# A change to a kernel

A Trainium2 kernel in Tile. Each change is traced through the code before it is run; then its result is given, and at the end why.

## The inputs

From the reference program:

~~~python
kernel_name = 'mk_sandwich_d1_jaxref_r2_a8ec8b'
~~~

The reference program's inputs, by name, type and shape:

~~~text
L0_attn_x: float32 [8, 2048, 512]
L0_attn_Wq: float32 [512, 512]
L0_attn_bq: float32 [512]
L0_attn_Wk: float32 [512, 512]
L0_attn_bk: float32 [512]
L0_attn_Wv: float32 [512, 512]
L0_attn_bv: float32 [512]
L0_attn_Wo: float32 [512, 512]
L0_attn_bo: float32 [512]
L0_ffn_attn_mask: bool [2048, 2048]
L0_ffn_Wg: float32 [512, 16]
L0_ffn_Wq: float32 [16, 512, 64]
L0_ffn_bq: float32 [16, 64]
L0_ffn_Wkv: float32 [16, 512, 128]
L0_ffn_bkv: float32 [16, 128]
L0_ffn_Wo: float32 [16, 64, 512]
L0_ffn_bo: float32 [512]
L0_ffn_ln_g: float32 [512]
L0_ffn_ln_b: float32 [512]
~~~

## The kernel

This version passes the check below.

~~~python
from contextlib import ExitStack
import concourse.bass as bass
import concourse.tile as tile
from concourse import mybir
from concourse._compat import with_exitstack
from concourse.masks import make_identity
F32 = mybir.dt.float32
BF16 = mybir.dt.bfloat16
AF = mybir.ActivationFunctionType
ALU = mybir.AluOpType
AX = mybir.AxisListType
ET = mybir.EngineType
PSUM = bass.MemoryType.PSUM
DRAM = bass.MemoryType.DRAM
EPS = 1e-5
FAR = -(2.0**100)
@with_exitstack
def head_attention_norms(
    ctx: ExitStack,
    tc: tile.TileContext,
    x: bass.AP,
    wqT: bass.AP,
    bq: bass.AP,
    wkT: bass.AP,
    bk: bass.AP,
    wvT: bass.AP,
    bv: bass.AP,
    woT: bass.AP,
    bo: bass.AP,
    ln_g: bass.AP,
    ln_b: bass.AP,
    out: bass.AP,
):
    nc = tc.nc
    NB, S, E = x.shape
    P = 128
    H, D = 16, 32
    assert NB // H == 0, "experts that take tokens"
    EC = E // P
    Q4 = 4
    UT = 512
    UPB = S // UT
    NU = NB * UPB
    NT = Q4 * NU
    SCALE = 1.0 / D**0.5
    const = ctx.enter_context(tc.tile_pool(name="const", bufs=1))
    xpool = ctx.enter_context(tc.tile_pool(name="xpool", bufs=5))
    pool2 = ctx.enter_context(tc.tile_pool(name="pool2", bufs=2))
    epool = ctx.enter_context(tc.tile_pool(name="epool", bufs=2))
    dpool = ctx.enter_context(tc.tile_pool(name="dpool", bufs=4))
    small = ctx.enter_context(tc.tile_pool(name="small", bufs=8))
    dram = ctx.enter_context(tc.tile_pool(name="dram", bufs=2, space=DRAM))
    ps_sc = ctx.enter_context(tc.tile_pool(name="ps_sc", bufs=2, space=PSUM))
    ps_pj = ctx.enter_context(tc.tile_pool(name="ps_pj", bufs=5, space=PSUM))
    ps_av = ctx.enter_context(tc.tile_pool(name="ps_av", bufs=1, space=PSUM))
    ident = const.tile([P, P], F32, name="ident")
    nhalf = const.tile([P, 1], F32, name="nhalf")
    sel = const.tile([P, P // 2, 2], BF16, name="sel")
    far = const.tile([P, 2 * P, 2], BF16, name="far")
    kx = const.tile([P, Q4, H, P], F32, name="kx")
    ex = const.tile([P, H, Q4, 32], F32, name="ex")
    bo3 = const.tile([P, E], BF16, name="bo3")
    ones = const.tile([P, P], BF16, name="ones")
    def make_masks():
        eye = ident[0:2, 0:2].unsqueeze(1)
        nc.vector.memset(sel, 0.0)
        nc.vector.memset(far, 0.0)
        nc.vector.tensor_copy(sel[0:2], eye.to_broadcast([2, P // 2, 2]))
        nc.vector.tensor_scalar(far[0:2], eye.to_broadcast([2, 2 * P, 2]), -1.0, -FAR, ALU.add, ALU.mult)
    weights, row_const, head_bias = {}, {}, {}
    def load_weight(name, src, parts=1):
        w = const.tile([P, EC, E], F32, name="w" + name)
        n = E // parts
        for i in range(parts):
            f = slice(n * i, n * i + n)
            nc.sync.dma_start(w[:, :, f], src.rearrange("(ec p) f -> p ec f", p=P)[:, :, f])
        weights[name] = w
    def load_head_bias(name, b):
        t = const.tile([P, Q4], F32, name="b" + name)
        with nc.allow_non_contiguous_dma(reason="head biases, once"):
            nc.gpsimd.dma_start(t, b.rearrange("(a p) -> p a", p=P))
        head_bias[name] = t
    def load_row(name, b):
        t = const.tile([P, E], F32, name="r" + name)
        nc.sync.dma_start(t, b.unsqueeze(0).to_broadcast([P, E]))
        row_const[name] = t
    def moments(t, name):
        st = small.tile([P, 6], F32, tag="st", name=f"st_{name}")
        mv = small.tile([P, 2], F32, tag="mv", name=f"mv_{name}")
        nc.vector.bn_stats(st, t)
        nc.vector.bn_aggr(mv, st)
        return mv
    def rsqrt(v, name, mul, add):
        rs = small.tile([P, 1], F32, tag="rs", name=f"rs_{name}")
        nc.gpsimd.tensor_scalar(rs, v, mul, add, ALU.mult, ALU.add)
        nc.gpsimd.tensor_tensor(rs, rs, nhalf, ALU.pow)
        return rs
    def centre_output():
        for i in range(Q4 + 1):
            t = weights["o"][:, i, :] if i < Q4 else row_const["o"]
            mv = moments(t, f"wo{i}")
            nc.vector.tensor_scalar(t, t, mv[:, 0:1], None, ALU.subtract)
        left = epool.tile([P, E], F32, tag="vn", name="left")
        part = epool.tile([P, E], BF16, tag="e", name="part")
        nc.vector.memset(ones, 0.0)
        nc.vector.memset(ones[0:3], 1.0)
        nc.vector.memset(bo3, 0.0)
        nc.vector.tensor_copy(left[0:1], row_const["o"][0:1])
        for i in range(3):
            nc.vector.tensor_copy(part[0:1], left[0:1])
            nc.sync.dma_start(bo3[i : i + 1, :], part[0:1])
            if i < 2:
                nc.vector.tensor_tensor(left[0:1], left[0:1], part[0:1], ALU.subtract)
    xs, xrs, xT = {}, {}, {}
    def load_x(t):
        if t < NT:
            xs[t] = xpool.tile([P, E], F32, tag="x", name=f"x_{t}")
            n, s = divmod(P * t, S)
            nc.sync.dma_start(xs[t], x[n, s : s + P, :])
    def stat_x(t):
        if t < NT:
            mv = moments(xs[t], f"x{t}")
            xrs[t] = mv, rsqrt(mv[:, 1:2], f"x{t}", 1.0, EPS)
    def norm_x(t):
        if t < NT:
            mv, rs = xrs.pop(t)
            nc.vector.tensor_scalar(xs[t], xs[t], mv[:, 0:1], rs, ALU.subtract, ALU.mult)
    def turn_x(t):
        if t < NT:
            u, J = divmod(t, Q4)
            if J == 0:
                xT[u] = pool2.tile([P, EC, UT], F32, tag="xT", name=f"xT_{u}")
            ps = ps_pj.tile([P, EC, P], F32, tag="pj", name=f"px_{t}")
            for ec in range(EC):
                nc.tensor.transpose(ps[:, ec, :], xs[t][:, ec * P : (ec + 1) * P], ident)
            del xs[t]
            return lambda: nc.scalar.copy(xT[u][:, :, P * J : P * J + P], ps)
    qd, vd, scratch = {}, {}, {}
    def project_qk(u, name, a):
        ps = ps_pj.tile([P, UT], F32, tag="pj", name=f"p{name}_{u}_{a}")
        for ec in range(EC):
            nc.tensor.matmul(
                ps, lhsT=weights[name][:, ec, P * a : P * a + P], rhs=xT[u][:, ec, :],
                start=(ec == 0), stop=(ec == EC - 1),
            )
        def evict():
            t = epool.tile([P, Q4, P], F32, tag="qk", name=f"{name}e_{u}_{a}", bufs=5)
            src, dst = ps.rearrange("p (J t) -> p J t", J=Q4), t
            if name == "k":
                src = ps.rearrange("p (J b m) -> p J b m", J=Q4, b=2)
                dst = t.rearrange("p J (m b) -> p J b m", b=2)
            nc.scalar.activation(dst, src, AF.Identity, bias=head_bias[name][:, a : a + 1])
            def write():
                if a == 0:
                    scratch[name] = dram.tile([E, UT], F32, tag=name + "s", name=f"{name}s_{u}")
                nc.sync.dma_start(scratch[name][P * a : P * a + P, :], t.rearrange("p J t -> p (J t)"))
            return write
        return evict
    def spread_qk(u, name):
        src = scratch[name].rearrange("(h d) (J t) -> J d h t", d=D, J=Q4)
        if name == "q":
            qd[u] = pool2.tile([P, H, P], F32, tag="qd", name=f"qd_{u}")
        for J in range(Q4):
            d = slice(32 * J, 32 * J + 32)
            nc.sync.dma_start(qd[u][d] if name == "q" else kx[d, J], src[J])
    def project_v(u, J):
        ps = ps_pj.tile([P, E], F32, tag="pj", name=f"pv_{u}_{J}")
        for ec in range(EC):
            nc.tensor.matmul(
                ps, lhsT=xT[u][:, ec, P * J : P * J + P], rhs=weights["v"][:, ec, :],
                start=(ec == 0), stop=(ec == EC - 1),
            )
        def evict():
            t = epool.tile([P, E], F32, tag="vn", name=f"vn_{u}_{J}")
            nc.vector.tensor_tensor(t, ps, row_const["v"], ALU.add)
            def write():
                if J == 0:
                    scratch["v"] = dram.tile([H, P, Q4, D], F32, tag="vs", name=f"vs_{u}")
                dst = scratch["v"][:, :, J, :].rearrange("h t d -> t h d")
                nc.sync.dma_start(dst, t.rearrange("p (h d) -> p h d", h=H))
            return write
        return evict
    def spread_v(u):
        src = scratch["v"].rearrange("h (b i m) J d -> i (h b) (m J d)", b=2, i=Q4)
        vd[u] = pool2.tile([P, 16, Q4, D], F32, tag="vd", name=f"vd_{u}", bufs=1)
        for i in range(Q4):
            nc.sync.dma_start(vd[u][32 * i : 32 * i + 32].rearrange("p m J d -> p (m J d)"), src[i])
    def project(u, item):
        name, i = item
        return project_v(u, i) if name == "v" else project_qk(u, name, i)
    oT, sm = {}, {}
    def scores(u, c):
        ps = ps_sc.tile([P, 4, P], F32, tag="sc", name=f"sc_{u}_{c}")
        nc.tensor.matmul(
            ps.rearrange("p g k -> p (g k)"),
            lhsT=sel.rearrange("a h p -> a (h p)"),
            rhs=far.rearrange("a h p -> a (h p)"),
            start=True, stop=False,
        )
        for rh in range(4):
            for i in range(Q4):
                m = 16 * i + 4 * c + rh
                nc.tensor.matmul(
                    ps[32 * i : 32 * i + 32, rh, :],
                    lhsT=qd[u].rearrange("p h (b m) -> p (h b) m", b=2)[:, :, m],
                    rhs=kx[:, :, :, 2 * m : 2 * m + 2],
                    start=False, stop=(rh == 3),
                    tile_position=(0, 32 * i),
                )
        sm[c] = ps.rearrange("p r (J k) -> p (r J) k", J=Q4)
    def soft_exp(u, c):
        g = sm[c]
        top = small.tile([P, 16], F32, tag="top", name=f"top_{u}_{c}")
        nc.vector.tensor_reduce(top, g, axis=AX.X, op=ALU.max)
        e = epool.tile([P, 16, 32], F32, tag="e", name=f"e_{u}_{c}")
        nc.vector.tensor_tensor(e, g, top.unsqueeze(2).to_broadcast([P, 16, 32]), ALU.subtract)
        nc.scalar.activation(e, e, AF.Exp, scale=SCALE)
        sm[c] = e
    def soft_scale(u, c):
        e = sm[c]
        den = small.tile([P, 16], F32, tag="den", name=f"den_{u}_{c}")
        nc.vector.tensor_reduce(den, e, axis=AX.X, op=ALU.add)
        nc.vector.reciprocal(den, den)
        nc.gpsimd.tensor_tensor(e, e, den.unsqueeze(2).to_broadcast([P, 16, 32]), ALU.mult)
    def soft_turn(u, c):
        e = sm.pop(c)
        t = epool.tile([P, 16, 32], F32, tag="eT", name=f"eT_{u}_{c}")
        nc.vector.transpose(t.rearrange("p g k -> p (g k)"), e.rearrange("p g k -> p (g k)"))
        for i in range(Q4):
            q = slice(32 * i, 32 * i + 32)
            nc.scalar.copy(ex[q, :, i, :], t[q])
    def weigh(u, c):
        ps = ps_av.tile([P, H, 32], F32, tag="av", name=f"av_{u}_{c}")
        for J in range(Q4):
            for rh in range(4):
                o = ps[32 * rh : 32 * rh + 32].rearrange("p h (J b i) -> p J i h b", J=Q4, b=2)
                nc.tensor.matmul(
                    o[:, J],
                    lhsT=vd[u][:, 4 * c + rh, J, :],
                    rhs=ex[:, 4 * rh + J].rearrange("p i k -> p (i k)"),
                    start=True, stop=True,
                    tile_position=(0, 32 * rh),
                )
        if c == 0:
            oT[u] = pool2.tile([P, Q4, Q4, 32, Q4], F32, tag="oT", name=f"oT_{u}")
        nc.scalar.copy(
            oT[u][:, c].rearrange("p k R h -> p k h R"), ps.rearrange("p (k h) R -> p k h R", k=Q4)
        )
    res, rows = {}, {}
    def rows_of(t, u, k):
        n, w = divmod(u, UPB)
        return t[n].rearrange("(h R) e -> R h e", h=H)[32 * w : 32 * w + 32, 4 * k : 4 * k + 4, :]
    def load_r(u, k):
        res[u, k] = dpool.tile([P, E], F32, tag="r", name=f"r_{u}_{k}")
        nc.sync.dma_start(res[u, k], rows_of(x, u, k))
    def bank(u, k):
        return ps_pj.tile([P, E], F32, tag="pj", name=f"pd_{u}_{k}")
    def project_rows(u, k, ps, cs, bias=False):
        for c in cs:
            nc.tensor.matmul(
                ps,
                lhsT=oT[u][:, c, k].rearrange("p R h -> p (R h)"),
                rhs=weights["o"][:, c, :],
                start=(c == 0), stop=(c == Q4 - 1 and not bias),
            )
        if bias:
            nc.tensor.matmul(ps, lhsT=ones, rhs=bo3, start=False, stop=True)
    def rows_sum(u, k, ps, bias):
        a = dpool.tile([P, E], F32, tag="a", name=f"a_{u}_{k}")
        ss = small.tile([P, 1], F32, tag="ss", name=f"ss_{u}_{k}")
        if bias:
            nc.scalar.activation(a, ps, AF.Square, accum_out=ss)
            y = ps
        else:
            nc.vector.tensor_tensor(a, ps, row_const["o"], ALU.add)
            nc.scalar.activation(ps, a, AF.Square, accum_out=ss)
            y = a
        rows[u, k] = a, y, rsqrt(ss, f"d0_{u}_{k}", 1.0 / E, EPS)
    def rows_add(u, k):
        a, y, rs = rows[u, k]
        r = res[u, k]
        nc.vector.scalar_tensor_tensor(r, y, rs, r, ALU.mult, ALU.add)
        mv = moments(r, f"d1_{u}_{k}")
        rows[u, k] = a, mv, rsqrt(mv[:, 1:2], f"d1_{u}_{k}", 1.0 + EPS, EPS * EPS)
    def rows_gain(u, k):
        a, mv, _ = rows[u, k]
        nc.vector.scalar_tensor_tensor(a, res[u, k], mv[:, 0:1], row_const["g"], ALU.subtract, ALU.mult)
    def rows_shift(u, k):
        a, _, rs = rows[u, k]
        nc.vector.scalar_tensor_tensor(a, a, rs, row_const["b"], ALU.mult, ALU.add)
    def rows_stat(u, k):
        a = rows[u, k][0]
        mv = moments(a, f"d2_{u}_{k}")
        rows[u, k] = a, mv, rsqrt(mv[:, 1:2], f"d2_{u}_{k}", 1.0, EPS)
    def rows_end(u, k):
        a, mv, rs = rows.pop((u, k))
        r = res.pop((u, k))
        nm = small.tile([P, 1], F32, tag="nm", name=f"nm_{u}_{k}")
        nc.vector.scalar_tensor_tensor(nm, mv[:, 0:1], -1.0, rs, ALU.mult, ALU.mult)
        nc.scalar.activation(a, a, AF.Identity, bias=nm, scale=rs)
        nc.gpsimd.tensor_tensor(a, a, r, ALU.add)
        return lambda: nc.sync.dma_start(rows_of(out, u, k), a)
    def order(*names):
        return [(name, i) for name in names for i in range(4)]
    B = order("q", "k", "v")
    def do(f, *args):
        if f is not None:
            return f(*args)
    def first_unit():
        make_identity(nc, ident)
        nc.vector.memset(nhalf, -0.5)
        for t in range(4):
            load_x(t)
        load_head_bias("k", bk)
        load_head_bias("q", bq)
        load_weight("k", wkT, parts=4)
        for t in range(4):
            stat_x(t)
            norm_x(t)
            do(turn_x(t))
        load_weight("q", wqT)
        load_x(4)
        load_weight("v", wvT)
        load_row("v", bv)
        make_masks()
        for J in range(Q4):
            nc.vector.memset(kx[:, J], 0.0)
        nc.gpsimd.memset(ex, 0.0)
        load_x(5)
        load_x(6)
        write = None
        for b, item in enumerate(order("k", "q", "v")):
            evict = project(0, item)
            do(write)
            write = evict()
            if b == 1:
                load_weight("o", woT)
            if b == 2:
                for name, src in (("o", bo), ("g", ln_g), ("b", ln_b)):
                    load_row(name, src)
            if b == 4:
                spread_qk(0, "k")
            if b == 8:
                spread_qk(0, "q")
            if b in (5, 7, 9, 11):
                t = 4 + (b - 5) // 2
                stat_x(t)
                norm_x(t)
                do(turn_x(t))
                load_x(t + 3)
        write()
        centre_output()
        load_x(11)
        stat_x(8)
        norm_x(8)
    def step(u, c):
        s = Q4 * u + c
        d = (u - 1, c - 1) if c else (u - 2, 3)
        if d[0] < 0:
            d = None
        scores(u, c)
        if u >= 1:
            load_r(u - 1, c)
        load_x(s + 12)
        if c == 0:
            spread_v(u)
        if d:
            rows_sum(*d, *pending.pop(), False)
        soft_exp(u, c)
        ea = project(u + 1, B[3 * c])
        if d:
            rows_add(*d)
        soft_scale(u, c)
        if d:
            rows_gain(*d)
        wa = ea()
        soft_turn(u, c)
        eb = project(u + 1, B[3 * c + 1])
        wa()
        if c == 3:
            spread_qk(u + 1, "k")
        if d:
            rows_shift(*d)
            rows_stat(*d)
        wb = eb()
        ex_ = turn_x(s + 8)
        do(ex_)
        stat_x(s + 9)
        ec = project(u + 1, B[3 * c + 2])
        wb()
        store = rows_end(*d) if d else None
        norm_x(s + 9)
        wc = ec()
        weigh(u, c)
        wc()
        if c == 1:
            spread_qk(u + 1, "q")
        do(store)
        if u >= 1:
            ps = bank(u - 1, c)
            project_rows(u - 1, c, ps, range(Q4))
            pending.append((ps,))
    def last_unit(u):
        spread_v(u)
        for k in range(Q4):
            load_r(u - 1, k)
        scores(u, 0)
        ds = [(u - 2, 3)] + [(u - 1, k) for k in range(Q4)]
        banks = {}
        def gather(c, ks):
            for k in ks:
                if c == 0:
                    banks[k] = bank(u, k)
                project_rows(u, k, banks[k], (c,), bias=(c == Q4 - 1))
        rows_sum(*ds[0], *pending.pop(), False)
        store = None
        for c in range(Q4):
            d, nxt = ds[c], ds[c + 1]
            soft_exp(u, c)
            if c < Q4 - 1:
                scores(u, c + 1)
            if c:
                store = rows_end(*ds[c - 1])
            rows_add(*d)
            ps = bank(*nxt)
            project_rows(*nxt, ps, range(Q4), bias=True)
            rows_sum(*nxt, ps, True)
            soft_scale(u, c)
            if c:
                store()
                load_r(u, c - 1)
            rows_gain(*d)
            rows_shift(*d)
            if c:
                weigh(u, c - 1)
                gather(c - 1, (0, 1, 2))
            soft_turn(u, c)
            rows_stat(*d)
        rows_add(*ds[4])
        store = rows_end(*ds[3])
        gather(0, (3,))
        gather(1, (3,))
        gather(2, (3,))
        weigh(u, 3)
        store()
        load_r(u, 3)
        rows_gain(*ds[4])
        rows_shift(*ds[4])
        rows_stat(*ds[4])
        gather(3, range(Q4))
        for k in range(Q4):
            if k == 3:
                store = rows_end(*ds[4])
            rows_sum(u, k, banks[k], True)
        for k in range(Q4 + 2):
            if k < Q4:
                rows_add(u, k)
            do(store)
            store = rows_end(u, k - 2) if k >= 2 else None
            if k < Q4:
                rows_gain(u, k)
            if 1 <= k <= Q4:
                rows_shift(u, k - 1)
                rows_stat(u, k - 1)
        store()
    pending = []
    with tc.manual_schedule():
        first_unit()
        for s in range(NT - Q4):
            step(*divmod(s, Q4))
        last_unit(NU - 1)
_SHAPE = (8, 2048, 512)
def kernel(**inputs):
    import numpy as _np
    import concourse.bacc as _bacc
    import concourse.tile as _tile
    from concourse import mybir as _mybir
    from concourse.bass_utils import run_bass_kernel_spmd as _run
    nc = _bacc.Bacc("TRN2", target_bir_lowering=False, num_devices=1)
    arrays, args = {}, []
    def give(name, a):
        a = _np.ascontiguousarray(a)
        arrays[f"in_{name}_dram"] = a
        args.append(nc.dram_tensor(f"in_{name}_dram", a.shape, _mybir.dt.from_np(a.dtype), kind="ExternalInput").ap())
    give("x", inputs["L0_attn_x"])
    for m in "qkvo":
        give(f"w{m}T", _np.asarray(inputs[f"L0_attn_W{m}"]).T)
        give(f"b{m}", inputs[f"L0_attn_b{m}"])
    give("ln_g", inputs["L0_ffn_ln_g"])
    give("ln_b", inputs["L0_ffn_ln_b"])
    args.append(nc.dram_tensor("out_dram", _SHAPE, _mybir.dt.float32, kind="ExternalOutput").ap())
    with _tile.TileContext(nc) as tc:
        head_attention_norms(tc, *args)
    r = _run(nc, [arrays], core_ids=[0])
    return r.results[0]["out_dram"]
~~~

## The check

Each version is built for the chip and then run in the instruction-level simulator with its race detector on. The run must end, and the outputs must be finite and agree with the reference within bounds. A version can fail by a data race, a semaphore race, a deadlock, NaN or inf, wrong values, a read of memory that it has not written, or a refusal by the build. The simulator fills memory that was never written with NaN and refuses most reads of bytes that still belong to an earlier tile. Tile gives a tile its slot at its first write; tiles of one tag take their slots in the order in which the code first writes them, while other ready work may be reordered; a deadlock over slots is found when the kernel is built. The race detector takes semaphore waits and drains, with what follows from them, as order. Queue order serves between TensorE's matmuls and transposes, except in the row-tile case below; on another engine it does not order a compute instruction's write after an earlier compute instruction's read, whatever the distance. It also counts as data races, when nothing orders them, two engines on one PSUM bank and 32-partition quadrant, reads included; two matmuls from different row tiles of one tiling mode into one bank and quadrant; and two Pool instructions in which different Q7 cores both read or both write the same 16 partitions, the cores being counted from each operand's start partition. A wait on an engine's compute instruction covers its earlier compute instructions. Most reads of SBUF or PSUM bytes last written under another tensor's name are refused, padding included.

## Change 1, to the kernel above

~~~diff
--- before.py
+++ after.py
@@ -57,7 +57,7 @@
     nhalf = const.tile([P, 1], F32, name="nhalf")
     sel = const.tile([P, P // 2, 2], BF16, name="sel")
     far = const.tile([P, 2 * P, 2], BF16, name="far")
-    kx = const.tile([P, Q4, H, P], F32, name="kx")
+    kx = [const.tile([P, Q4, H, 32], F32, name=f"kx{i}") for i in range(2)]
     ex = const.tile([P, H, Q4, 32], F32, name="ex")
     bo3 = const.tile([P, E], BF16, name="bo3")
     ones = const.tile([P, P], BF16, name="ones")
@@ -147,22 +147,22 @@
             t = epool.tile([P, Q4, P], F32, tag="qk", name=f"{name}e_{u}_{a}", bufs=5)
             src, dst = ps.rearrange("p (J t) -> p J t", J=Q4), t
             if name == "k":
-                src = ps.rearrange("p (J b m) -> p J b m", J=Q4, b=2)
-                dst = t.rearrange("p J (m b) -> p J b m", b=2)
+                src = ps.rearrange("p (g b m) -> p g b m", b=2, m=16)
+                dst = t.rearrange("p J (g m b) -> p (J g) b m", m=16, b=2)
             nc.scalar.activation(dst, src, AF.Identity, bias=head_bias[name][:, a : a + 1])
             def write():
                 if a == 0:
-                    scratch[name] = dram.tile([E, UT], F32, tag=name + "s", name=f"{name}s_{u}")
-                nc.sync.dma_start(scratch[name][P * a : P * a + P, :], t.rearrange("p J t -> p (J t)"))
+                    scratch[name, u] = dram.tile([E, UT], F32, tag=name + "s", name=f"{name}s_{u}")
+                nc.sync.dma_start(scratch[name, u][P * a : P * a + P, :], t.rearrange("p J t -> p (J t)"))
             return write
         return evict
-    def spread_qk(u, name):
-        src = scratch[name].rearrange("(h d) (J t) -> J d h t", d=D, J=Q4)
+    def spread(u, name, c):
         if name == "q":
-            qd[u] = pool2.tile([P, H, P], F32, tag="qd", name=f"qd_{u}")
+            qd[u, c] = pool2.tile([P, H, 32], F32, tag="qd", name=f"qd_{u}_{c}", bufs=3)
+        src = scratch[name, u].rearrange("(h d) (J c t) -> c J d h t", d=D, J=Q4, c=Q4)[c]
         for J in range(Q4):
-            d = slice(32 * J, 32 * J + 32)
-            nc.sync.dma_start(qd[u][d] if name == "q" else kx[d, J], src[J])
+            p = slice(32 * J, 32 * J + 32)
+            nc.sync.dma_start(qd[u, c][p] if name == "q" else kx[c % 2][p, J], src[J])
     def project_v(u, J):
         ps = ps_pj.tile([P, E], F32, tag="pj", name=f"pv_{u}_{J}")
         for ec in range(EC):
@@ -175,22 +175,25 @@
             nc.vector.tensor_tensor(t, ps, row_const["v"], ALU.add)
             def write():
                 if J == 0:
-                    scratch["v"] = dram.tile([H, P, Q4, D], F32, tag="vs", name=f"vs_{u}")
-                dst = scratch["v"][:, :, J, :].rearrange("h t d -> t h d")
+                    scratch["v", u] = dram.tile([H, P, Q4, D], F32, tag="vs", name=f"vs_{u}")
+                dst = scratch["v", u][:, :, J, :].rearrange("h t d -> t h d")
                 nc.sync.dma_start(dst, t.rearrange("p (h d) -> p h d", h=H))
             return write
         return evict
-    def spread_v(u):
-        src = scratch["v"].rearrange("h (b i m) J d -> i (h b) (m J d)", b=2, i=Q4)
-        vd[u] = pool2.tile([P, 16, Q4, D], F32, tag="vd", name=f"vd_{u}", bufs=1)
+    def spread_v(u, half):
+        src = scratch["v", u].rearrange("h (c b i r) J d -> i b h c (r J d)", c=Q4, b=2, i=Q4)
+        vd[u, half] = pool2.tile([P, 2, 4, Q4, D], F32, tag="vd", name=f"vd_{u}_{half}")
         for i in range(Q4):
-            nc.sync.dma_start(vd[u][32 * i : 32 * i + 32].rearrange("p m J d -> p (m J d)"), src[i])
+            for b in range(2):
+                dst = vd[u, half][32 * i + b : 32 * i + 32 : 2].rearrange("p c r J d -> p c (r J d)")
+                nc.sync.dma_start(dst, src[i, b, :, 2 * half : 2 * half + 2])
     def project(u, item):
         name, i = item
         return project_v(u, i) if name == "v" else project_qk(u, name, i)
     oT, sm = {}, {}
     def scores(u, c):
         ps = ps_sc.tile([P, 4, P], F32, tag="sc", name=f"sc_{u}_{c}")
+        q = qd.pop((u, c)).rearrange("p h (b m) -> p (h b) m", b=2)
         nc.tensor.matmul(
             ps.rearrange("p g k -> p (g k)"),
             lhsT=sel.rearrange("a h p -> a (h p)"),
@@ -199,11 +202,11 @@
         )
         for rh in range(4):
             for i in range(Q4):
-                m = 16 * i + 4 * c + rh
+                m = 4 * i + rh
                 nc.tensor.matmul(
                     ps[32 * i : 32 * i + 32, rh, :],
-                    lhsT=qd[u].rearrange("p h (b m) -> p (h b) m", b=2)[:, :, m],
-                    rhs=kx[:, :, :, 2 * m : 2 * m + 2],
+                    lhsT=q[:, :, m],
+                    rhs=kx[c % 2][:, :, :, 2 * m : 2 * m + 2],
                     start=False, stop=(rh == 3),
                     tile_position=(0, 32 * i),
                 )
@@ -230,44 +233,41 @@
             q = slice(32 * i, 32 * i + 32)
             nc.scalar.copy(ex[q, :, i, :], t[q])
     def weigh(u, c):
-        ps = ps_av.tile([P, H, 32], F32, tag="av", name=f"av_{u}_{c}")
+        ps = ps_av.tile([P, Q4, 2, H, Q4], F32, tag="av", name=f"av_{u}_{c}")
         for J in range(Q4):
             for rh in range(4):
-                o = ps[32 * rh : 32 * rh + 32].rearrange("p h (J b i) -> p J i h b", J=Q4, b=2)
                 nc.tensor.matmul(
-                    o[:, J],
-                    lhsT=vd[u][:, 4 * c + rh, J, :],
+                    ps[32 * rh : 32 * rh + 32, :, :, :, J].rearrange("p i b h -> p i h b"),
+                    lhsT=vd[u, c // 2][:, c % 2, rh, J, :],
                     rhs=ex[:, 4 * rh + J].rearrange("p i k -> p (i k)"),
                     start=True, stop=True,
                     tile_position=(0, 32 * rh),
                 )
-        if c == 0:
-            oT[u] = pool2.tile([P, Q4, Q4, 32, Q4], F32, tag="oT", name=f"oT_{u}")
-        nc.scalar.copy(
-            oT[u][:, c].rearrange("p k R h -> p k h R"), ps.rearrange("p (k h) R -> p k h R", k=Q4)
-        )
+        t = epool.tile([P, Q4, P], F32, tag="oT", name=f"oT_{u}_{c}")
+        nc.scalar.copy(t, ps.rearrange("p i b h J -> p i (b h J)"))
+        oT[u, c] = t
     res, rows = {}, {}
-    def rows_of(t, u, k):
+    def rows_of(t, u, c, b):
         n, w = divmod(u, UPB)
-        return t[n].rearrange("(h R) e -> R h e", h=H)[32 * w : 32 * w + 32, 4 * k : 4 * k + 4, :]
-    def load_r(u, k):
-        res[u, k] = dpool.tile([P, E], F32, tag="r", name=f"r_{u}_{k}")
-        nc.sync.dma_start(res[u, k], rows_of(x, u, k))
-    def bank(u, k):
-        return ps_pj.tile([P, E], F32, tag="pj", name=f"pd_{u}_{k}")
-    def project_rows(u, k, ps, cs, bias=False):
-        for c in cs:
+        return t[n].rearrange("(h w J c b) e -> w c b h J e", h=H, w=UPB, J=Q4, c=Q4)[w, c, b]
+    def load_r(u, c):
+        res[u, c] = dpool.tile([P, E], F32, tag="r", name=f"r_{u}_{c}")
+        for b in range(2):
+            nc.sync.dma_start(res[u, c][64 * b : 64 * b + 64], rows_of(x, u, c, b))
+    def project_rows(u, c, bias=False):
+        t = oT.pop((u, c))
+        ps = ps_pj.tile([P, E], F32, tag="pj", name=f"pd_{u}_{c}")
+        for i in range(Q4):
             nc.tensor.matmul(
-                ps,
-                lhsT=oT[u][:, c, k].rearrange("p R h -> p (R h)"),
-                rhs=weights["o"][:, c, :],
-                start=(c == 0), stop=(c == Q4 - 1 and not bias),
+                ps, lhsT=t[:, i, :], rhs=weights["o"][:, i, :],
+                start=(i == 0), stop=(i == Q4 - 1 and not bias),
             )
         if bias:
             nc.tensor.matmul(ps, lhsT=ones, rhs=bo3, start=False, stop=True)
-    def rows_sum(u, k, ps, bias):
-        a = dpool.tile([P, E], F32, tag="a", name=f"a_{u}_{k}")
-        ss = small.tile([P, 1], F32, tag="ss", name=f"ss_{u}_{k}")
+        return ps
+    def rows_sum(u, c, ps, bias):
+        a = dpool.tile([P, E], F32, tag="a", name=f"a_{u}_{c}")
+        ss = small.tile([P, 1], F32, tag="ss", name=f"ss_{u}_{c}")
         if bias:
             nc.scalar.activation(a, ps, AF.Square, accum_out=ss)
             y = ps
@@ -275,31 +275,34 @@
             nc.vector.tensor_tensor(a, ps, row_const["o"], ALU.add)
             nc.scalar.activation(ps, a, AF.Square, accum_out=ss)
             y = a
-        rows[u, k] = a, y, rsqrt(ss, f"d0_{u}_{k}", 1.0 / E, EPS)
-    def rows_add(u, k):
-        a, y, rs = rows[u, k]
-        r = res[u, k]
+        rows[u, c] = a, y, rsqrt(ss, f"d0_{u}_{c}", 1.0 / E, EPS)
+    def rows_add(u, c):
+        a, y, rs = rows[u, c]
+        r = res[u, c]
         nc.vector.scalar_tensor_tensor(r, y, rs, r, ALU.mult, ALU.add)
-        mv = moments(r, f"d1_{u}_{k}")
-        rows[u, k] = a, mv, rsqrt(mv[:, 1:2], f"d1_{u}_{k}", 1.0 + EPS, EPS * EPS)
-    def rows_gain(u, k):
-        a, mv, _ = rows[u, k]
-        nc.vector.scalar_tensor_tensor(a, res[u, k], mv[:, 0:1], row_const["g"], ALU.subtract, ALU.mult)
-    def rows_shift(u, k):
-        a, _, rs = rows[u, k]
+        mv = moments(r, f"d1_{u}_{c}")
+        rows[u, c] = a, mv, rsqrt(mv[:, 1:2], f"d1_{u}_{c}", 1.0 + EPS, EPS * EPS)
+    def rows_gain(u, c):
+        a, mv, _ = rows[u, c]
+        nc.vector.scalar_tensor_tensor(a, res[u, c], mv[:, 0:1], row_const["g"], ALU.subtract, ALU.mult)
+    def rows_shift(u, c):
+        a, _, rs = rows[u, c]
         nc.vector.scalar_tensor_tensor(a, a, rs, row_const["b"], ALU.mult, ALU.add)
-    def rows_stat(u, k):
-        a = rows[u, k][0]
-        mv = moments(a, f"d2_{u}_{k}")
-        rows[u, k] = a, mv, rsqrt(mv[:, 1:2], f"d2_{u}_{k}", 1.0, EPS)
-    def rows_end(u, k):
-        a, mv, rs = rows.pop((u, k))
-        r = res.pop((u, k))
-        nm = small.tile([P, 1], F32, tag="nm", name=f"nm_{u}_{k}")
+    def rows_stat(u, c):
+        a = rows[u, c][0]
+        mv = moments(a, f"d2_{u}_{c}")
+        rows[u, c] = a, mv, rsqrt(mv[:, 1:2], f"d2_{u}_{c}", 1.0, EPS)
+    def rows_end(u, c):
+        a, mv, rs = rows.pop((u, c))
+        r = res.pop((u, c))
+        nm = small.tile([P, 1], F32, tag="nm", name=f"nm_{u}_{c}")
         nc.vector.scalar_tensor_tensor(nm, mv[:, 0:1], -1.0, rs, ALU.mult, ALU.mult)
         nc.scalar.activation(a, a, AF.Identity, bias=nm, scale=rs)
         nc.gpsimd.tensor_tensor(a, a, r, ALU.add)
-        return lambda: nc.sync.dma_start(rows_of(out, u, k), a)
+        def store():
+            for b in range(2):
+                nc.sync.dma_start(rows_of(out, u, c, b), a[64 * b : 64 * b + 64])
+        return store
     def order(*names):
         return [(name, i) for name in names for i in range(4)]
     B = order("q", "k", "v")
@@ -314,8 +317,10 @@
         load_head_bias("k", bk)
         load_head_bias("q", bq)
         load_weight("k", wkT, parts=4)
+        stat_x(0)
         for t in range(4):
-            stat_x(t)
+            if t < 3:
+                stat_x(t + 1)
             norm_x(t)
             do(turn_x(t))
         load_weight("q", wqT)
@@ -323,13 +328,16 @@
         load_weight("v", wvT)
         load_row("v", bv)
         make_masks()
-        for J in range(Q4):
-            nc.vector.memset(kx[:, J], 0.0)
+        for i in range(2):
+            nc.vector.memset(kx[i], 0.0)
         nc.gpsimd.memset(ex, 0.0)
         load_x(5)
         load_x(6)
         write = None
         for b, item in enumerate(order("k", "q", "v")):
+            if b in (4, 6, 8, 10):
+                stat_x(b // 2 + 2)
+                norm_x(b // 2 + 2)
             evict = project(0, item)
             do(write)
             write = evict()
@@ -339,135 +347,103 @@
                 for name, src in (("o", bo), ("g", ln_g), ("b", ln_b)):
                     load_row(name, src)
             if b == 4:
-                spread_qk(0, "k")
+                spread(0, "k", 0)
             if b == 8:
-                spread_qk(0, "q")
+                spread(0, "q", 0)
+                centre_output()
             if b in (5, 7, 9, 11):
                 t = 4 + (b - 5) // 2
-                stat_x(t)
-                norm_x(t)
                 do(turn_x(t))
                 load_x(t + 3)
         write()
-        centre_output()
         load_x(11)
-        stat_x(8)
-        norm_x(8)
-    def step(u, c):
-        s = Q4 * u + c
-        d = (u - 1, c - 1) if c else (u - 2, 3)
-        if d[0] < 0:
-            d = None
+    def step(s):
+        u, c = divmod(s, Q4)
+        d = divmod(s - 1, Q4) if s else None
         scores(u, c)
-        if u >= 1:
-            load_r(u - 1, c)
+        load_r(u, c)
+        if c < 2:
+            spread_v(u, c)
+        if c < Q4 - 1:
+            spread(u, "k", c + 1)
+            spread(u, "q", c + 1)
         load_x(s + 12)
-        if c == 0:
-            spread_v(u)
+        soft_exp(u, c)
+        stat_x(s + 8)
+        soft_scale(u, c)
         if d:
-            rows_sum(*d, *pending.pop(), False)
-        soft_exp(u, c)
+            rows_sum(*d, project_rows(*d), False)
+        soft_turn(u, c)
+        norm_x(s + 8)
         ea = project(u + 1, B[3 * c])
         if d:
             rows_add(*d)
-        soft_scale(u, c)
-        if d:
             rows_gain(*d)
         wa = ea()
-        soft_turn(u, c)
-        eb = project(u + 1, B[3 * c + 1])
-        wa()
-        if c == 3:
-            spread_qk(u + 1, "k")
         if d:
             rows_shift(*d)
             rows_stat(*d)
+        eb = project(u + 1, B[3 * c + 1])
+        wa()
         wb = eb()
         ex_ = turn_x(s + 8)
         do(ex_)
-        stat_x(s + 9)
+        store = rows_end(*d) if d else None
         ec = project(u + 1, B[3 * c + 2])
         wb()
-        store = rows_end(*d) if d else None
-        norm_x(s + 9)
+        if c == 3:
+            spread(u + 1, "k", 0)
+            spread(u + 1, "q", 0)
         wc = ec()
         weigh(u, c)
+        do(store)
         wc()
-        if c == 1:
-            spread_qk(u + 1, "q")
-        do(store)
-        if u >= 1:
-            ps = bank(u - 1, c)
-            project_rows(u - 1, c, ps, range(Q4))
-            pending.append((ps,))
     def last_unit(u):
-        spread_v(u)
-        for k in range(Q4):
-            load_r(u - 1, k)
+        def loads(c):
+            load_r(u, c)
+            if c < 2:
+                spread_v(u, c)
+            if c < Q4 - 1:
+                spread(u, "k", c + 1)
+                spread(u, "q", c + 1)
+        ds = [(u - 1, 3)] + [(u, c) for c in range(Q4)]
+        loads(0)
         scores(u, 0)
-        ds = [(u - 2, 3)] + [(u - 1, k) for k in range(Q4)]
-        banks = {}
-        def gather(c, ks):
-            for k in ks:
-                if c == 0:
-                    banks[k] = bank(u, k)
-                project_rows(u, k, banks[k], (c,), bias=(c == Q4 - 1))
-        rows_sum(*ds[0], *pending.pop(), False)
+        soft_exp(u, 0)
+        rows_sum(*ds[0], project_rows(*ds[0], bias=True), True)
         store = None
         for c in range(Q4):
-            d, nxt = ds[c], ds[c + 1]
-            soft_exp(u, c)
             if c < Q4 - 1:
+                loads(c + 1)
                 scores(u, c + 1)
-            if c:
-                store = rows_end(*ds[c - 1])
+            soft_scale(u, c)
+            if c < Q4 - 1:
+                soft_exp(u, c + 1)
+            d = ds[c - 1] if c else None
+            if d:
+                rows_add(*d)
+            soft_turn(u, c)
+            weigh(u, c)
+            if d:
+                rows_gain(*d)
+                rows_shift(*d)
+                rows_stat(*d)
+            ps = project_rows(u, c, bias=True)
+            rows_sum(u, c, ps, True)
+            do(store)
+            store = rows_end(*d) if d else None
+        for d in ds[3:]:
             rows_add(*d)
-            ps = bank(*nxt)
-            project_rows(*nxt, ps, range(Q4), bias=True)
-            rows_sum(*nxt, ps, True)
-            soft_scale(u, c)
-            if c:
-                store()
-                load_r(u, c - 1)
             rows_gain(*d)
+            do(store)
             rows_shift(*d)
-            if c:
-                weigh(u, c - 1)
-                gather(c - 1, (0, 1, 2))
-            soft_turn(u, c)
             rows_stat(*d)
-        rows_add(*ds[4])
-        store = rows_end(*ds[3])
-        gather(0, (3,))
-        gather(1, (3,))
-        gather(2, (3,))
-        weigh(u, 3)
+            store = rows_end(*d)
         store()
-        load_r(u, 3)
-        rows_gain(*ds[4])
-        rows_shift(*ds[4])
-        rows_stat(*ds[4])
-        gather(3, range(Q4))
-        for k in range(Q4):
-            if k == 3:
-                store = rows_end(*ds[4])
-            rows_sum(u, k, banks[k], True)
-        for k in range(Q4 + 2):
-            if k < Q4:
-                rows_add(u, k)
-            do(store)
-            store = rows_end(u, k - 2) if k >= 2 else None
-            if k < Q4:
-                rows_gain(u, k)
-            if 1 <= k <= Q4:
-                rows_shift(u, k - 1)
-                rows_stat(u, k - 1)
-        store()
-    pending = []
     with tc.manual_schedule():
         first_unit()
         for s in range(NT - Q4):
-            step(*divmod(s, Q4))
+            step(s)
         last_unit(NU - 1)
 _SHAPE = (8, 2048, 512)
 def kernel(**inputs):
~~~

### Trace

1. The diff, hunk by hunk.
 - `kx` becomes two const tiles [128,4,16,32].
 - `project_qk` permutes K per 32 tokens, and `scratch` is keyed by (name, u).
 - `spread_qk` becomes `spread(u,name,c)`, with `qd` [128,16,32] at bufs=3.
 - `spread_v` loads halves into `vd` [128,2,4,4,32], bufs 2, over stride-2 partitions.
 - `scores` takes m = 4i+rh.
 - `weigh` uses PSUM layout [P,i,b,h,J], and `oT` becomes an epool tile per chunk.
 - `rows_of`, `load_r` and the store use 64-row halves. `project_rows` returns its bank. The k to c edits are renames.
 - `first_unit` moves stat, norm and `centre_output`.
 - `step` and `last_unit` are reordered, and `pending` goes.

2. Space. `kx` goes from 32768 to 2*8192 = 16384 B per partition, `qd` from 16384 to 6144, `vd` stays at 8192 (2*4096), and `oT` goes from 16384 to 2*2048. SBUF use falls. PSUM stays at 2+5+1 = 8 banks. Could the two `kx` tiles share one const slot? They are named `kx0` and `kx1`; `load_weight` likewise makes four live tiles from one variable `w`, told apart by `name=` alone. Separate slots.

3. K and Q indices. K eviction: `ps.rearrange("p (g b m) -> p g b m", b=2, m=16)` gives g=16, so token 32g+16b+m goes to position 32g+2m+b. In `"p J (g m b) -> p (J g) b m"` J has stride 128 and g has 4 steps of 32, so they merge; both sides are [P,16,2,16]. `spread` splits columns as `(J c t)`, t of 32, and [c][J] is [32,16,32], equal to `kx[c % 2][p, J]`. Q: t' = 16b+m, m = 4i+rh, so the token is 32c+16b+4i+rh. K columns `2m:2m+2` with m up to 15 stay inside 32 and name the same token pair. (h b) merges, with strides 32 and 16. The mask pairs parities b and b', still the minor index on both sides. Off-diagonal `kx` blocks stay zero: `nc.vector.memset(kx[i], 0.0)` covers each tile and `spread` writes only block J at partitions 32J. Consistent.

4. V. `"h (c b i r) J d -> i b h c (r J d)"` gives token 32c+16b+4i+r, matching Q with r=rh. (r J d) is contiguous, 512 elements. `dst` is `vd[...][32 * i + b : 32 * i + 32 : 2]`: 16 partitions for b=0 and for b=1 (33..63 for i=1), shape [16,2,512]; the source is [16 h, 2 c, 512]. Partition 32i+2h+b equals the key index (h b) of the transposed block. Is a partition step of 2 legal? The SBUF page's one-row step in dim 0 binds compute engines; the DMA page forbids whole-partition steps only in non-leading dims, and here only dim 0 does so. Eight DMAs fill all 128 partitions, so `lhsT=vd[u, c // 2][:, c % 2, rh, J, :]` reads written bytes.

5. Output side. `ps[32*rh.., :, :, :, J]` is [32,4,2,16], turned to i,h,b: 128 columns, matching `ex` columns (i,(h b)). J=0..3 covers every column of the bank, and rh covers the quadrants; each matmul is its own start/stop group on disjoint columns, so a later `first_mm` clears bits and leaves data. Does the flattening give the right rows? Token s = 512w+128J+t of head h lands at row h*128+s//16, column (s%16)*32+d, as the old (h R) layout implies. s//16 = 32w+8J+2c+b and s%16 = 4i+rh. Chunk i of Wo with partition 32rh+d agrees, and `rows_of` `(h w J c b)` gives h*128+32w+8J+2c+b with b = 2048/1024 = 2. Lhs columns `(b h J)` are 64b+4h+J; the DMA halves 64b carry [16 h,4 J,512]. The 64-row tile against [16,4,512] is the same kind of shape pair as the earlier [128,512] against [32,4,512], with equal element order. Matches.

6. Scratch and first writes.
 - In `first_unit`, order k,q,v: at b=4 `do(write)` has just written k3, then `spread(0,"k",0)`; at b=8 q3, then `spread(0,"q",0)`. `write()` after the loop finishes v3.
 - In `step`, c=0 makes q0-q2, c=1 q3,k0,k1, c=2 k2,k3,v0, c=3 v1-v3. `spread(u + 1, "k", 0)` at c=3 follows k3 (c=2, `wb`). `spread_v(u+1,0)` comes a step after `wc`.
 - Scratch u is read until (u,2) for q/k. Scratch u+2 is first written at (u+1,0). For v, reads end at (u,1) and vs of u+2 starts at (u+1,2).

7. `kx` reuse. At (u,c), after `scores(u,c)`, `spread(u,"k",c+1)` writes `kx[(c+1)%2]`, last read by `scores(u,c-1)`. At c=3 it writes `kx[0]`, last read at c=2. The const tiles are fixed, and Tile emits waits for write-after-read. `last_unit` starts with `loads(0)`, writing `kx[1]` for chunk 1, while `kx[0]` and `qd[u,0]` came from step (31-1,3). No unwritten read.

8. x pipeline. `load_x(s+12)` in step s needs the slot of s+7, turned in step s-1; live tiles are s+8..s+12, five. `stat_x`, `norm_x`, `turn_x` of s+8 run in that order. In `first_unit`, b=4,6,8,10 stat and norm tiles 4..7, turned at 5,7,9,11, then loads 7..10 and 11 at the end. Tile 8 is no longer normalised there; step 0 does it. `xT[u+2]` replaces `xT[u]`, whose projections ended in unit u-1. Closed.

9. `centre_output` at b=8 takes `left` from tag "vn" after `vn_0_0`. b=9 writes `vn_0_1` in the slot of `left`, whose reads precede it in code; b=10 writes `vn_0_2` in the slot of `vn_0_0`, which `do(write)` stored at b=9. Weights o were requested at b=1 and row o at b=2. No cycle. It precedes every `project_rows`.

10. `step` tails. At s=0 `d` is None. At s=1 `project_rows(0,0)` pops the `oT` written by `weigh(0,0)`. `oT` has two slots with at most two alive. pj banks: pd is released by Square in `rows_sum` before `ea` is opened, and each later bank is evicted in code order, fewer than five open.

11. `last_unit`. `ds[0]`=(30,3). Trip 0: scores 0 and 1 take two "sc" banks; `soft_exp(u,0)` read bank 0 first, and "e" holds two. Trip 2: `loads(3)` writes a fifth "r", the slot of `ds[0]`, last read by the Pool add in `rows_end` at trip 1. Trip 3: the fifth "a" reuses `ds[0]`'s, stored at trip 2 by `do(store)`. Banks held for y: at most ds[c-1] and (u,c) plus one. `d` runs ds[0],ds[1],ds[2] in trips 1..3, then `ds[3:]` is (u,2),(u,3); stores follow one behind, with the last `store()`. Every row is finished once.

12. Engines. New compute operands start at partitions 0, 32rh or 32i, with no Pool access to PSUM and no new row tile: positions stay (0,32*rh) and (0,32*i). Vector pairs start in quadrant 0. Small tags with eight slots hold few live tiles.

13. No fault was found. The riskiest access is the stride-2 partition DMA into `vd`; it closes on `dst = vd[u, half][32 * i + b : 32 * i + 32 : 2]` stepping partitions in dim 0 only. The index algebra agrees end to end, so the forecast is a pass; residual risk lies in how the builder takes the strided forms.

Verdict before the run: it passes the check (chance of passing: 88 in 100).

### Result

The version passed the check.

## Why change 1 passed

A near version deadlocked:

~~~text
DeadlockException: Deadlock detected!
Tile r_31_3_18213 (needed by I-18214, InstDMACopy from kernel.py::255) is waiting for a slot of tag 'r' of pool 'dpool' (bufs=3); all of that tag's slots are held by r_31_0_17978, r_31_1_18033, r_31_2_18117.
Tile a_31_2_18290 (needed by I-18292, InstActivation from kernel.py::271) is waiting for a slot of tag 'a' of pool 'dpool' (bufs=3); all of that tag's slots are held by a_30_3_18027, a_31_0_18111, a_31_1_18203.
If the tiles on a line above must be live at the same time, raise bufs= for their tag or give some of them another tag.
  line 464, in kernel: with _tile.TileContext(nc) as tc:
~~~

From that version to this one (the hunks that bear on the fault; 6 others are left out):

~~~diff
--- before.py
+++ after.py
@@ -48,5 +48,5 @@
     pool2 = ctx.enter_context(tc.tile_pool(name="pool2", bufs=2))
     epool = ctx.enter_context(tc.tile_pool(name="epool", bufs=2))
-    dpool = ctx.enter_context(tc.tile_pool(name="dpool", bufs=3))
+    dpool = ctx.enter_context(tc.tile_pool(name="dpool", bufs=4))
     small = ctx.enter_context(tc.tile_pool(name="small", bufs=8))
     dram = ctx.enter_context(tc.tile_pool(name="dram", bufs=2, space=DRAM))
~~~

The place most likely to break is the slot rotation of `dpool` in the rewritten `last_unit`. Tags `r` and `a` each carry five tiles there: (30,3) and (31,0) to (31,3).

With `bufs=4`, `r_31_3` in trip 2 takes the slot of `r_30_3`, last read by the Pool add of `rows_end` in trip 1. `a_31_2` still has a fourth slot. `a_31_3` in trip 3 takes that of `a_30_3`, whose store is issued at the end of trip 2.

With `bufs=3` the message shows both tags full. `r_31_3` needs `r_31_0`, which is freed only by `rows_end` of (31,0), late in trip 2. `a_31_2` needs `a_30_3`, which is freed by `do(store)`, and in code that follows `loads(c + 1)` on the same sync queue.

The likely cycle is this: the load waits for `rows_end`. Its ScalarE activation stands behind the Square that writes `a_31_2`. That Square waits for the store, and the store stands behind the load. The message names the two waits and the holders; the queue links are read from the code.

The deciding rule is from the message: a tile waits until a slot of its tag is free. The line `tc.tile_pool(name="dpool", bufs=4)` stands unchanged in the kernel before the change.

The trace in hindsight. The forecast was right. Step 11 decided it: "fifth "r"" in trip 2 and "fifth "a"" in trip 3 both recount correctly, and each reuses the slot of (30,3) after its last use. It did not follow the sync and ScalarE queue order that turns three slots into a cycle. Step 13 ranked the stride-2 partition DMA as riskiest, while the near version broke at the rotation of step 11. The pass settles for the simulator the doubt of step 13 about "strided forms", and the index algebra of steps 3 to 5 within the bounds of the check. It says nothing about a chip run.

To carry over. When a software-pipelined tail is reordered, count the live tiles of each tag per trip, and check whether the release that a load waits for stands behind that load through its own queue or another engine's queue.
